# Spreading and pacing the indirect scatters and gathers of the expert layer, and reordering the sync queue at the end of attention

A Trainium2 kernel in raw Bass, reviewed for correctness before it was run.

## The reference

~~~python
import numpy as np
import jax
import jax.numpy as jnp
def _softmax(x, axis=-1):
    return jax.nn.softmax(x, axis=axis)
def _gelu(x):
    return jax.nn.gelu(x, approximate=True)
def _silu(x):
    return jax.nn.silu(x)
def _sigmoid(x):
    return jax.nn.sigmoid(x)
def _layernorm(x, axis=-1, eps=1e-05):
    m = jnp.mean(x, axis=axis, keepdims=True)
    v = jnp.var(x, axis=axis, keepdims=True)
    return (x - m) / jnp.sqrt(v + eps)
def _scatter_add(tgt, idx, src, axis=0):
    return tgt.at[idx].add(src)
def _segment_sum(src, seg, n):
    return jax.ops.segment_sum(src, seg, n)
kernel_name = 'mk_sandwich_d1_jaxref_r4_3895c6'
def setup_inputs(seed: int=0):
    np.random.seed(seed)
    _w = jnp.asarray
    def _L0_attn_setup():
        import jax, jax.numpy as jnp
        import numpy as np
        import math
        B, S, D = (4, 512, 256)
        H = 16
        HD = D // H
        DL = 64
        LAMBDA_DECAY = 0.01
        key = jax.random.key(seed)
        ks = jax.random.split(key, 8)
        sc = lambda fan_in: 1.0 / math.sqrt(fan_in)
        return {'x': jax.random.normal(ks[0], (B, S, D), dtype=jnp.float32), 'W_q': jax.random.normal(ks[1], (D, D), dtype=jnp.float32) * sc(D), 'W_k': jax.random.normal(ks[2], (D, D), dtype=jnp.float32) * sc(D), 'W_v': jax.random.normal(ks[3], (D, D), dtype=jnp.float32) * sc(D), 'W_o': jax.random.normal(ks[4], (D, D), dtype=jnp.float32) * sc(D), 'W_down_kv': jax.random.normal(ks[5], (D, DL), dtype=jnp.float32) * sc(D), 'W_up_k': jax.random.normal(ks[6], (DL, D), dtype=jnp.float32) * sc(DL), 'W_up_v': jax.random.normal(ks[7], (DL, D), dtype=jnp.float32) * sc(DL)}
    _L0_attn_in = _L0_attn_setup()
    def _L0_ffn_setup():
        import jax, jax.numpy as jnp
        import numpy as np
        HIDDEN = 256
        N_ROUTED = 16
        N_SHARED = 2
        TOP_K = 2
        MID_R = HIDDEN // 4
        MID_S = HIDDEN // 2
        key = jax.random.key(seed)
        ks = jax.random.split(key, 8)
        s = 0.02
        return {'x': jax.random.normal(ks[0], (2, 256, HIDDEN), dtype=jnp.float32), 'router_w': jax.random.normal(ks[1], (HIDDEN, N_ROUTED), dtype=jnp.float32) * s, 'wg_r': jax.random.normal(ks[2], (N_ROUTED, HIDDEN, MID_R), dtype=jnp.float32) * s, 'wu_r': jax.random.normal(ks[3], (N_ROUTED, HIDDEN, MID_R), dtype=jnp.float32) * s, 'wd_r': jax.random.normal(ks[4], (N_ROUTED, MID_R, HIDDEN), dtype=jnp.float32) * s, 'wg_s': jax.random.normal(ks[5], (N_SHARED, HIDDEN, MID_S), dtype=jnp.float32) * s, 'wu_s': jax.random.normal(ks[6], (N_SHARED, HIDDEN, MID_S), dtype=jnp.float32) * s, 'wd_s': jax.random.normal(ks[7], (N_SHARED, MID_S, HIDDEN), dtype=jnp.float32) * s}
    _L0_ffn_in = _L0_ffn_setup()
    _d = {'L0_attn_x': _L0_attn_in['x'], 'L0_attn_W_q': _L0_attn_in['W_q'], 'L0_attn_W_k': _L0_attn_in['W_k'], 'L0_attn_W_v': _L0_attn_in['W_v'], 'L0_attn_W_o': _L0_attn_in['W_o'], 'L0_attn_W_down_kv': _L0_attn_in['W_down_kv'], 'L0_attn_W_up_k': _L0_attn_in['W_up_k'], 'L0_attn_W_up_v': _L0_attn_in['W_up_v'], 'L0_ffn_router_w': _L0_ffn_in['router_w'], 'L0_ffn_wg_r': _L0_ffn_in['wg_r'], 'L0_ffn_wu_r': _L0_ffn_in['wu_r'], 'L0_ffn_wd_r': _L0_ffn_in['wd_r'], 'L0_ffn_wg_s': _L0_ffn_in['wg_s'], 'L0_ffn_wu_s': _L0_ffn_in['wu_s'], 'L0_ffn_wd_s': _L0_ffn_in['wd_s']}
    _x0 = _d['L0_attn_x']
    _d['L0_attn_x'] = jax.random.normal(jax.random.fold_in(jax.random.key(seed), 1), (2, 2048, 256), dtype=_x0.dtype)
    del _x0
    return _d
def reference(L0_attn_x, L0_attn_W_q, L0_attn_W_k, L0_attn_W_v, L0_attn_W_o, L0_attn_W_down_kv, L0_attn_W_up_k, L0_attn_W_up_v, L0_ffn_router_w, L0_ffn_wg_r, L0_ffn_wu_r, L0_ffn_wd_r, L0_ffn_wg_s, L0_ffn_wu_s, L0_ffn_wd_s):
    def _L0_attn_ref(x, W_q, W_k, W_v, W_o, W_down_kv, W_up_k, W_up_v):
        import jax, jax.numpy as jnp
        import numpy as np
        import math
        B, S, D = (4, 512, 256)
        H = 16
        HD = D // H
        DL = 64
        LAMBDA_DECAY = 0.01
        b, s, d = x.shape
        q = x @ W_q
        k = x @ W_k
        v = x @ W_v
        latent_kv = (k + v) @ W_down_kv
        k_rec = (latent_kv @ W_up_k).reshape(b, s, H, HD).transpose(0, 2, 1, 3)
        v_rec = (latent_kv @ W_up_v).reshape(b, s, H, HD).transpose(0, 2, 1, 3)
        qh = q.reshape(b, s, H, HD).transpose(0, 2, 1, 3)
        scores = jnp.einsum('bhqd,bhkd->bhqk', qh, k_rec) / math.sqrt(d)
        t = jnp.arange(s, dtype=jnp.float32)
        decay = jnp.exp(-LAMBDA_DECAY * jnp.abs(t[:, None] - t[None, :]))
        scores = scores * decay[None, None, :, :]
        attn = jax.nn.softmax(scores, axis=-1)
        out = jnp.einsum('bhqk,bhkd->bhqd', attn, v_rec)
        out = out.transpose(0, 2, 1, 3).reshape(b, s, d)
        return out @ W_o
    def _L0_ffn_ref(x, router_w, wg_r, wu_r, wd_r, wg_s, wu_s, wd_s):
        import jax, jax.numpy as jnp
        import numpy as np
        HIDDEN = 256
        N_ROUTED = 16
        N_SHARED = 2
        TOP_K = 2
        MID_R = HIDDEN // 4
        MID_S = HIDDEN // 2
        orig_shape = x.shape
        flat = x.reshape(-1, orig_shape[-1])
        gs = jnp.einsum('td,ndm->tnm', flat, wg_s)
        us = jnp.einsum('td,ndm->tnm', flat, wu_s)
        out = jnp.einsum('tnm,nmd->td', jax.nn.silu(gs) * us, wd_s)
        logits = (flat @ router_w).astype(jnp.float32)
        probs = jax.nn.softmax(logits, axis=-1)
        weights, indices = jax.lax.top_k(probs, TOP_K)
        weights = weights / (weights.sum(axis=-1, keepdims=True) + 1e-09)
        weights = weights.astype(x.dtype)
        comb = jnp.sum(jax.nn.one_hot(indices, N_ROUTED, dtype=x.dtype) * weights[..., None], axis=1)
        g = jnp.einsum('td,edm->tem', flat, wg_r)
        u = jnp.einsum('td,edm->tem', flat, wu_r)
        h = jax.nn.silu(g) * u
        h = h * comb[:, :, None]
        out = out + jnp.einsum('tem,emd->td', h, wd_r)
        return out.reshape(orig_shape)
    x = L0_attn_x
    x = x + _layernorm(_L0_attn_ref(_layernorm(x, axis=-1), L0_attn_W_q, L0_attn_W_k, L0_attn_W_v, L0_attn_W_o, L0_attn_W_down_kv, L0_attn_W_up_k, L0_attn_W_up_v), axis=-1)
    x = x + _layernorm(_L0_ffn_ref(_layernorm(x, axis=-1), L0_ffn_router_w, L0_ffn_wg_r, L0_ffn_wu_r, L0_ffn_wd_r, L0_ffn_wg_s, L0_ffn_wu_s, L0_ffn_wd_s), axis=-1)
    return x
_drawn_inputs = setup_inputs
def setup_inputs(seed=0):
    import zlib
    import numpy as np
    out = dict(_drawn_inputs(seed))
    spreads = {}
    factors = {}
    for name, (base, spread) in spreads.items():
        noise = np.random.default_rng([zlib.crc32(name.encode()), seed]).standard_normal(out[name].shape)
        drawn = base * np.exp(spread * noise) if base else spread * noise
        out[name] = jnp.asarray(drawn.astype(out[name].dtype))
    for name, factor in factors.items():
        out[name] = (out[name] * factor).astype(out[name].dtype)
    return out
~~~

## The kernel before

This version passed the check below.

Parts that the change does not touch are left out, as marked.

~~~python
import numpy as np
import concourse.bass as bass
from concourse import mybir
from contextlib import ExitStack
F32 = mybir.dt.float32
U32 = mybir.dt.uint32
I32 = mybir.dt.int32
BF16 = mybir.dt.bfloat16
F32R = mybir.dt.float32r
ALU = mybir.AluOpType
ACT = mybir.ActivationFunctionType
AX = mybir.AxisListType
P = 128
B, S, D = 2, 2048, 256
T = B * S
H, HD = 16, 16
LAT = 64
DECAY = 0.01
KD = D // P
STRIP = 32
KT = S // P
CH = 512
QC = S // CH
CT = CH // P
NB = T // CH
NE, MR = 16, 64
NSH, MS = 2, 128
HT = (NSH * MS + NE * MR) // P
EPT = P // MR
LN_EPS = 1e-5
TOP_EPS = 1e-9
SAFE = 60.0
STACK_ROWS = 6 * HD
STACK_DMAS = 12
TILE_ROWS = 4 * HD
HALVES_DMAS = 16
BF16_ONES = float(np.array([0x3F803F80], np.uint32).view(np.float32)[0])
PRIME = 2
NT = 48
ROWS_X = NE * S
FLAGS = 936
def aligned(at):
    return (at + 31) // 32 * 32
def emit(nc, io):
    ctx = ExitStack()
    with ctx:
        sb = lambda n, s, d=F32: ctx.enter_context(nc.sbuf_tensor(n, s, d))
        given = []
        def sem(n):
            given.append(nc.alloc_semaphore(n))
# ... lines 51 to 65 left out
        ps = ctx.enter_context(nc.psum_tensor("ps", [P, 8, CH], F32))
        dram = lambda n, s: nc.dram_tensor(n, s, F32, kind="Internal").ap()
        attn_dram = dram("attn_dram", [T, D])
        halves_dram = nc.dram_tensor("halves_dram", [4, B * H, HD, 2, S], F32, kind="Internal").ap()
        xs_dram = [dram(f"xs_dram{b}", [ROWS_X, D]) for b in range(B)]
        y_dram = [dram(f"y_dram{b}", [NT * P, D]) for b in range(B)]
        parts_dram = nc.dram_tensor("parts_dram", [4, 3, B * H, HD, S], BF16, kind="Internal").ap()
# ... lines 73 to 79 left out
        with nc.If(beyond == 1):
# ... lines 81 to 83 left out
            common["sem"] = lambda n: nc.alloc_semaphore("s_" + n)
# ... lines 85 to 95 left out
def chunk_at(c):
    return slice(c * CH, (c + 1) * CH) if isinstance(c, int) else bass.ds(c * CH, CH)
def store_parts(sp, parts_dram, part, rows, cols, which, done):
    for a in range(2):
        dst = parts_dram[2 * which + a].rearrange("i h d s -> i (h d) s")[:, rows, cols]
        sp.dma_start(dst.rearrange("i r s -> r i s"), part[:, which, a]).then_inc(done, 16)
def load_stack(sp, stack, parts_dram, m, par, done):
    for kind in range(4):
        src = parts_dram[kind].rearrange("i h d s -> i (h d) s")[:, bass.ds(m * HD, HD)]
        for pt, row, count in ((0, 0, 3), (1, 3, 2), (2, 5, 1)):
            parts = src[pt:pt + 1].to_broadcast([count, HD, S]) if kind < 2 else src[0:count]
            sp.dma_start(stack[row * HD:(row + count) * HD, par, kind, :], parts).then_inc(done, 16)
def store_halves(sp, halves_dram, part, rows, c, which, done):
    at = (c % 2) * (S // 2) + (c // 2) * CH if which == 0 else c * CH
    cols = slice(at, at + CH) if isinstance(at, int) else bass.ds(at, CH)
    for a in range(2):
        dst = halves_dram[2 * which + a].rearrange("h d i s -> (h d) i s")[rows, :, cols]
        sp.dma_start(dst, part[:, which, a]).then_inc(done, 16)
def load_halves(sp, K_st, Q_st, halves_dram, m, par, done):
    for a in range(2):
        keys = halves_dram[2 + a].rearrange("h d i s -> (h d) i s")[bass.ds(m * HD, HD)]
        queries = halves_dram[a].rearrange("h d i s -> (h d i) s")[bass.ds(m * 2 * HD, 2 * HD)]
        for g in range(2):
            for i in range(2):
                at = g * TILE_ROWS + 2 * HD * i
                src = keys[:, i:i + 1, :].to_broadcast([HD, 2, S])
                sp.dma_start(K_st[at:at + 2 * HD, par, a, :].bitcast(F32), src).then_inc(done, 16)
                src = queries[:, g * (S // 2):(g + 1) * (S // 2)]
                sp.dma_start(Q_st[at:at + 2 * HD, par, a, :].bitcast(F32), src).then_inc(done, 16)
def prologue(nc, io, sem, ident, xT, V_all, decay, small, w_qk, w_unit, K_st, Q_st, work, ps, halves_dram, **_):
    w_k = carve(work, 0, KD, D)
# ... lines 127 to 159 left out
    with nc.Block() as block:
# ... lines 161 to 204 left out
        def _(dve):
# ... lines 206 to 227 left out
            for n in range(NB):
                dve.wait_ge(x_in[n % 4], 16 * (n // 4 + 1))
                for j in range(CT):
                    i = nc.vector.bn_stats(bn[:, n, j], xin[:, n % 4, j])
                i.then_inc(stats, 1)
                dve.wait_ge(stats, n + 1)
                for j in range(CT):
                    i = nc.vector.bn_aggr(mv[:, n, j], bn[:, n, j])
                i.then_inc(aggr, 1)
                dve.wait_ge(aggr, n + 1)
                nc.vector.tensor_scalar(neg_mean[:, n], mv[:, n, :, 0], -1.0, None, ALU.mult)
                nc.vector.tensor_scalar(ve[:, n], mv[:, n, :, 1], LN_EPS, None, ALU.add).then_inc(var_eps, 1)
                if n == 1:
                    dve.wait_ge(eff_ps, 1)
# ... lines 242 to 326 left out
def attention(nc, sem, ident, xT, V_all, decay, small, w_qk, w_unit, K_st, Q_st, work, ps, attn_dram, halves_dram, first_block, **_):
# ... lines 328 to 340 left out
    FALL, RISE = 0, 1
    ACC = 6
# ... lines 343 to 348 left out
    NSTEP = KT
    HALF = S // 2
    NHALF = 2 * NSTEP
    NPAIR = B * H // 2
    PPU = P // HD // 2
    SCALE = 1.0 / D ** 0.5
    PREPS = 2 * (NPAIR - PPU)
# ... lines 356 to 388 left out
    with nc.Block() as block:
        @block.sync
        def _(sp):
            def store_att(it):
                wait(sp, "att_sb", 2 * it + 2)
                dst = attn_dram.rearrange("(b t p) (u d) -> b u p t d", b=B, p=P, d=2 * HD)
                sp.dma_start(dst[bass.ds(it // (H // 2), 1), bass.ds(it % (H // 2), 1)].rearrange("b u p t d -> p (b u t) d"), att).then_inc(s_["att_out"], 16)
            def pair(it, prep, first, last):
                for par in range(2):
                    n = it * 2 + par
                    end = last and par
                    if par == 1 and prep:
                        for which in range(2):
                            wait(sp, "prep_sb", 2 * it + which + 1)
                            store_halves(sp, halves_dram, part, bass.ds((it // PPU + 1) * P, P), it % PPU, which, s_[f"out{which}"])
                    if not end:
                        wait(sp, "sc_ps", n * NHALF)
                        if not first or par:
                            for which in range(2):
                                wait(sp, f"out{which}", (it + par) // PPU * (32 * QC))
                        load_halves(sp, K_st, Q_st, halves_dram, n + 1, 1 - par, s_[f"stk{1 - par}"])
                    if par == 0 and not first:
                        store_att(it - 1)
                    if end:
                        wait(sp, "att_out", 16 * H // 2)
                        wait(sp, "w", NPAIR - PPU)
                        wait(sp, "proj_ps", PREPS)
                        wait(sp, "prep_sb", PREPS)
                        first_block["sync"](sp)
                        wait(sp, "sc_ps", n * NHALF)
                        first_block["weights"](sp, 0)
            pairs(sp, pair)
            wait(sp, "sc_ps", B * H * NHALF)
            first_block["weights"](sp, 1)
            store_att(NPAIR - 1)
            first_block["next_block"](sp)
        @block.gpsimd
        def _(pool):
            first_block["gpsimd_start"](pool)
            prime(pool, "vg", "w", "att_out", "stk0", "stk1", "out0", "out1")
            def values(m, par):
                nc.gpsimd.tensor_copy(Vg[:, par, :, 0:HD], V_all[:, bass.ds(m, 1)].rearrange("p o k d -> p (o k) d")).then_inc(s_["vg"], 1)
            def weights(half):
                nc.gpsimd.tensor_copy(w_unit[:, :, :, :], w_qk[:, :, :, bass.ds(half * P, P)]).then_inc(s_["w"], 1)
            nc.gpsimd.memset(Vg, 0.0).then_inc(vg_set, 1)
            pool.wait_ge(vg_set, 1)
            nc.gpsimd.memset(Vg.rearrange("p a k c -> p (a k) c")[:, :, HD:HD + 1], 1.0).then_inc(vg_set, 1)
            pool.wait_ge(vg_set, 2)
            values(0, 0)
            def pair(it, prep, first, last):
                for par in range(2):
                    n = it * 2 + par
                    if par == 0 and prep:
                        wait(pool, "proj_ps", 2 * it)
# ... lines 443 to 446 left out
                    else:
                        wait(pool, "prep_sb", PREPS)
                        nc.gpsimd.tensor_tensor(after_bd, bound[:, 0:1], bound[:, 1:2], ALU.mult)
                        nc.gpsimd.partition_all_reduce(bound_all, bound, P, bass.bass_isa.ReduceOp.max).then_inc(bd_all, 1)
                        first_block["first_factors"](pool, 0)
                        first_block["second_factors"](pool, 0)
            pairs(pool, pair)
        @block.vector
        def _(dve):
# ... lines 456 to 490 left out
            def set_flag():
                dve.wait_ge(bd_all, 1)
                nc.vector.tensor_tensor(bound_new[:, 0:1], bound_all[:, 0:1], bound_all[:, 1:2], ALU.mult).then_inc(bd_link, 1)
                dve.wait_ge(bd_link, 1)
                nc.vector.tensor_scalar(flags[:, 0:1], bound_new[:, 0:1], SAFE, None, ALU.is_gt).then_inc(flag, 1)
            def pair(it, prep, first, last):
                for par in range(2):
# ... lines 498 to 622 left out
def prologue_shifted(nc, io, sem, ident, xT, V_all, decay, small, w_qk, w_unit, stack, part, work, ps, parts_dram, **_):
# ... lines 624 to 656 left out
    with nc.Block() as block:
# ... lines 658 to 708 left out
        def _(dve):
# ... lines 710 to 735 left out
            for n in range(NB):
                dve.wait_ge(x_in[n % 4], 16 * (n // 4 + 1))
                for j in range(CT):
                    i = nc.vector.bn_stats(bn[:, n, j], xin[:, n % 4, j])
                i.then_inc(stats, 1)
                dve.wait_ge(stats, n + 1)
                for j in range(CT):
                    i = nc.vector.bn_aggr(mv[:, n, j], bn[:, n, j])
                i.then_inc(aggr, 1)
                dve.wait_ge(aggr, n + 1)
                nc.vector.tensor_scalar(neg_mean[:, n], mv[:, n, :, 0], -1.0, None, ALU.mult)
                nc.vector.tensor_scalar(ve[:, n], mv[:, n, :, 1], LN_EPS, None, ALU.add).then_inc(var_eps, 1)
                if n == 1:
                    dve.wait_ge(eff_ps, 1)
# ... lines 750 to 834 left out
def attention_shifted(nc, sem, ident, xT, V_all, decay, small, w_qk, w_unit, stack, part, work, ps, attn_dram, parts_dram, first_block, **_):
# ... lines 836 to 854 left out
    QL, QU, KL, KU = range(4)
    ACC = 6
# ... lines 857 to 863 left out
    NSTEP = KT
    HALF = S // 2
    NHALF = 2 * NSTEP
    NPAIR = B * H // 2
    PPU = P // HD // 2
    ROWS = 6 * HD
    SCALE = 1.0 / D ** 0.5
# ... lines 871 to 907 left out
    with nc.Block() as block:
        @block.sync
        def _(sp):
            def store_att(it):
                wait(sp, "att_sb", 2 * it + 2)
                dst = attn_dram.rearrange("(b t p) (u d) -> b u p t d", b=B, p=P, d=2 * HD)
                sp.dma_start(dst[bass.ds(it // (H // 2), 1), bass.ds(it % (H // 2), 1)].rearrange("b u p t d -> p (b u t) d"), att).then_inc(s_["att_out"], 16)
            def shift_rows(m, par):
                wait(sp, "mx_link", 4 * (m + 1))
# ... lines 917 to 921 left out
            def pair(it, prep, first, last):
                for par in range(2):
# ... lines 924 to 932 left out
                        store_att(it - 1)
                    if end:
                        wait(sp, "att_out", 16 * H // 2)
                        wait(sp, "w", NPAIR - PPU)
                        wait(sp, "proj_ps", 2 * (NPAIR - PPU))
                        wait(sp, "prep_sb", 2 * (NPAIR - PPU))
                        first_block["sync"](sp)
                        wait(sp, "sc_ps", n * NHALF)
                        first_block["weights"](sp, 0)
                    if par == 0 and prep:
                        for which in range(2):
                            wait(sp, "prep_sb", 2 * it + which + 1)
                            store_parts(sp, parts_dram, part, bass.ds((it // PPU + 1) * P, P), chunk_at(it % PPU), which, s_[f"out{which}"])
                    if not end:
                        guarded(sp, it + par, lambda: shift_rows(n + 1, 1 - par), {"mx_rows": 6 * 16})
            pairs(sp, pair)
            wait(sp, "sc_ps", B * H * NHALF)
            first_block["weights"](sp, 1)
            store_att(NPAIR - 1)
            first_block["next_block"](sp)
        @block.gpsimd
        def _(pool):
            first_block["gpsimd_start"](pool)
            prime(pool, "dg", "bd_all", "vg", "w", "att_out", "stk0", "stk1", "out0", "out1", "mx_rows")
            def values(m, par):
                nc.gpsimd.tensor_copy(Vg[:, par, :, 0:HD], V_all[:, bass.ds(m, 1)].rearrange("p o k d -> p (o k) d")).then_inc(s_["vg"], 1)
            def weights(half):
                nc.gpsimd.tensor_copy(w_unit[:, :, :, :], w_qk[:, :, :, bass.ds(half * P, P)]).then_inc(s_["w"], 1)
            def bounds(slot):
                wait(pool, "bd", slot + 1)
                nc.gpsimd.tensor_tensor(after_bd, bound[:, 0:1], bound[:, 1:2], ALU.mult)
                nc.gpsimd.partition_all_reduce(bound_all, bound, P, bass.bass_isa.ReduceOp.max).then_inc(s_["bd_all"], 1)
            bounds(0)
            wait(pool, "bd_all", 1)
            nc.gpsimd.memset(Vg, 0.0).then_inc(vg_set, 1)
            pool.wait_ge(vg_set, 1)
            nc.gpsimd.memset(Vg.rearrange("p a k c -> p (a k) c")[:, :, HD:HD + 1], 1.0).then_inc(vg_set, 1)
            pool.wait_ge(vg_set, 2)
# ... lines 971 to 996 left out
        def _(dve):
            first_block["vector_start"](dve)
            prime(dve, *"proj_free prep_link prep_sb o_sb rden_sb att_sb d_sb mx_mul mx_red mx_all mx_neg mx_link mx_part z_add bd bd_link flag".split())
            def prepare(c, which, k, bank):
                at = slice(c * CH, (c + 1) * CH) if isinstance(c, int) else bass.ds(c * CH, CH)
                pt = part[:, which]
                wait(dve, "prep_sb", k)
# ... lines 1004 to 1017 left out
            def set_flag(slot):
# ... lines 1019 to 1021 left out
                at = flags[:, slot:slot + 1] if isinstance(slot, int) else flags[:, bass.ds(slot, 1)]
                nc.vector.tensor_scalar(at, bound_new[:, 0:1], SAFE, None, ALU.is_gt).then_inc(s_["flag"], 1)
            def normalise(m, par):
                wait(dve, "pv_done", (m + 1) * NSTEP)
# ... lines 1026 to 1043 left out
            def maxima(m, par, bank):
# ... lines 1045 to 1054 left out
                wait(dve, "mx_all", m + 1)
                nc.vector.tensor_scalar(mneg[:, 0:KT], mneg[:, 0:KT], -1.0, None, ALU.mult).then_inc(s_["mx_neg"], 1)
                wait(dve, "mxT_ps", m + 1)
                if not isinstance(m, int) or m:
# ... lines 1059 to 1238 left out
def layer(nc, io, sem, ident, xT, V_all, decay, small, w_qk, w_unit, stack, part, work, ps, attn_dram, xs_dram, y_dram, attend, **rest):
    SG, SU, DOWN, GU, TR, R = 0, 1, (2, 3), (4, 7), 5, 6
# ... lines 1241 to 1281 left out
    aT, hid_s = carve(work, 15360, KD, CH), carve(work, 16384, NSH, CH)
    yg = [xT[:, par, 0:CT * 2 * D].rearrange("p (j i d) -> p j i d", j=CT, i=2) for par in range(2)]
    tail = part[:, :, :, :, :].rearrange("p a b i c -> p (a b i c)").bitcast(F32)
    y, xn0, x1b = (carve(tail, i * CT * D, CT, D) for i in range(3))
    xn = [xn0, x1b]
    AFTER_ATT = 1088
# ... lines 1288 to 1303 left out
    put_sb, get_sb, tab_sb = sem("f_put_sb"), sem("f_get_sb"), sem("f_tab_sb")
    put_done = [sem(f"put_done{i}") for i in range(2)]
    sg_ps, su_ps, silu_sb, hid_sb, sd_ps, zs_sb = (sem("f_" + n) for n in ("sg_ps", "su_ps", "silu_sb", "hid_sb", "sd_ps", "zs_sb"))
    xs_in = [sem(f"xs_in{i}") for i in range(3)]
    tr_ps, tr_sb, gu_ps, gate_sb, wb_sb, hr_sb, hT_ps, hT_sb, dn_ps, y_done = (sem("f_" + n) for n in (
        "tr_ps", "tr_sb", "gu_ps", "gate_sb", "wb_sb", "hr_sb", "hT_ps", "hT_sb", "dn_ps", "y_done"))
    y_out = [sem(f"y_out{i}") for i in range(2)]
    yg_in = [sem(f"yg_in{i}") for i in range(2)]
    first_sb, sum_sb, ve3, rs3, sh3, zn_sb, res_sb = (sem("f_" + n) for n in ("first_sb", "sum_sb", "ve3", "rs3", "sh3", "zn_sb", "res_sb"))
    out_done = [sem(f"out_done{i}") for i in range(2)]
    def need(eng, s, v):
        if v > 0:
            eng.wait_ge(s, v)
    by_block = lambda ap: ap.rearrange("(n j p) d -> p n j d", j=CT, p=P)
    a_dram = by_block(attn_dram)
    x_dram = by_block(io["L0_attn_x"].rearrange("b s d -> (b s) d"))
    out_dram = by_block(io["out"].rearrange("b s d -> (b s) d"))
    tiles_at = lambda n: slice(n * CT, (n + 1) * CT)
    x1_of = lambda r: x1b if r == 0 else x1[:, tiles_at(r), :]
    NP = NT // 2
    ORDER = [("T1", 1), ("LA", 2), ("EX", 0), ("KX", 0), ("Y", 1), ("TP", 0, 0), ("TP", 0, 1), ("RK", 0), ("U", 0, 0), ("PL", 0), ("CA", 0),
             ("S1", 1), ("U", 0, 1), ("N1", 1, 0), ("N1", 1, 1), ("LX", 2), ("H", 0, 0), ("S2", 1), ("H", 0, 1), ("N2", 1)]
    ORDER += [("SC", 0, j) for j in range(CT)]
    for r in (1, 2):
        ORDER += [("T1", r + 1), ("LA", r + 2), ("D", r - 1, 0), ("Y", r + 1), ("Z", r - 1, 0), ("T2", r), ("D", r - 1, 1), ("S1", r + 1),
                  ("LG", r), ("Z", r - 1, 1), ("N1", r + 1, 0), ("N1", r + 1, 1), ("LX", r + 2), ("U", r, 0), ("EX", r), ("U", r, 1), ("S2", r + 1),
                  ("TP", r, 0), ("TP", r, 1), ("H", r, 0), ("RK", r), ("H", r, 1), ("N2", r + 1), ("PL", r), ("CA", r)]
        ORDER += [("SC", r, j) for j in range(CT)]
    ORDER += [("T2", 3), ("T1", 4), ("LA", 5), ("LG", 3), ("D", 2, 0), ("EX", 3), ("Z", 2, 0), ("Y", 4), ("D", 2, 1), ("TP", 3, 0), ("TP", 3, 1),
              ("RK", 3), ("Z", 2, 1), ("S1", 4), ("PL", 3), ("SC", 3, 0), ("N1", 4, 0), ("N1", 4, 1), ("LX", 5), ("SC", 3, 1)]
    ORDER += [("T1", 5), ("LA", 6), ("S2", 4), ("U", 3, 0), ("TB", 0, 0), ("Y", 5), ("N2", 4), ("SC", 3, 2), ("H", 3, 0), ("T2", 4), ("U", 3, 1), ("S1", 5),
              ("TB", 0, 1), ("TB", 0, 2), ("LG", 4), ("N1", 5, 0), ("N1", 5, 1), ("LX", 6), ("SC", 3, 3), ("H", 3, 1), ("TB", 0, 3), ("EX", 4), ("D", 3, 0), ("S2", 5),
              ("Z", 3, 0), ("FE", 0), ("D", 3, 1), ("TP", 4, 0), ("TP", 4, 1), ("Z", 3, 1), ("RK", 4), ("N2", 5), ("PL", 4), ("CA", 4)]
    ORDER += [("SC", 4, j) for j in range(CT)]
    for r, i in ((5, -1), (6, 5)):
        ORDER += [("T1", r + 1), ("LA", r + 2), ("P", 0, i), ("T2", r), ("FR", 0, 2 * r - 10), ("P", 0, i + 1), ("LG", r), ("Y", r + 1), ("EX", r), ("FR", 0, 2 * r - 9),
                  ("P", 0, i + 2), ("S1", r + 1), ("P", 0, i + 3), ("TP", r, 0), ("N1", r + 1, 0), ("P", 0, i + 4),
                  ("TP", r, 1), ("RK", r), ("N1", r + 1, 1), ("LX", r + 2), ("P", 0, i + 5), ("PL", r), ("S2", r + 1), ("CA", r), ("N2", r + 1)]
        ORDER += [("SC", r, j) for j in range(CT)]
    ORDER += [("T2", 7), ("P", 0, 11), ("LG", 7), ("P", 0, 12), ("EX", 7), ("P", 0, 13), ("TP", 7, 0), ("P", 0, 14), ("TP", 7, 1), ("RK", 7), ("P", 0, 15), ("PL", 7)]
    ORDER += [("SC", 7, j) for j in range(CT)]
    ORDER += [("P", 0, 16), ("TB", 1, 0), ("P", 0, 17), ("TB", 1, 1), ("P", 0, 18), ("TB", 1, 2), ("P", 0, 19), ("TB", 1, 3), ("P", 0, 20), ("FR", 1, 0), ("P", 0, 21),
              ("FR", 1, 1), ("P", 0, 22), ("FR", 1, 2), ("P", 0, 23), ("FE", 1), ("FR", 1, 3), ("U", 4, 0), ("P", 0, 24), ("H", 4, 0), ("P", 0, 25), ("U", 4, 1)]
    behind = {i: [] for i in range(-1, NP + 2)}
    behind[-1] += [("H", 4, 1)]
    behind[0] += [("D", 4, 0), ("Z", 4, 0)]
    behind[1] += [("D", 4, 1), ("Z", 4, 1)]
    behind[-1] += [("GA", 0), ("GA", 1)]
    for n, i in enumerate((5, 9, 13, 16)):
        for k in range(4):
            behind[i + k].append(("SM", n, k))
        behind[i + 4] += [("ST", n, 0)]
        behind[i + 5] += [("ST", n, 1), ("F3", n)]
        if n < 2:
            behind[i + 5].append(("GA", n + 2))
        behind[i + 6].append(("N3", n, 0))
        behind[i + 7].append(("N3", n, 1))
        behind[i + 8].append(("AD", n))
    for i in range(-1, NP + 2):
        ORDER += [("P", 1, i)] + behind[i]
    sums = lambda n: [("SM", n, k) for k in range(4)]
    stats = lambda n: [("ST", n, 0), ("ST", n, 1)]
    norm = lambda n: [("N3", n, 0), ("N3", n, 1)]
    ORDER += [("GA", 4), ("GA", 5), ("U", 5, 0), ("H", 5, 0), ("U", 5, 1), ("H", 5, 1), ("U", 6, 0), ("D", 5, 0), ("D", 5, 1), ("Z", 5, 0), ("Z", 5, 1), ("U", 6, 1)]
    ORDER += sums(4) + [("H", 6, 0)] + stats(4) + [("F3", 4), ("GA", 6), ("U", 7, 0), ("H", 6, 1), ("D", 6, 0)] + norm(4) + [("D", 6, 1), ("Z", 6, 0), ("Z", 6, 1), ("U", 7, 1)]
    ORDER += sums(5) + [("H", 7, 0), ("AD", 4)] + stats(5) + [("F3", 5), ("GA", 7), ("H", 7, 1), ("D", 7, 0), ("D", 7, 1)] + norm(5) + [("Z", 7, 0), ("Z", 7, 1)]
    ORDER += sums(6) + [("AD", 5)] + stats(6) + [("F3", 6)] + norm(6)
    ORDER += sums(7) + stats(7) + [("F3", 7), ("AD", 6)] + norm(7) + [("AD", 7)]
    uses = {"T1": (T1, T1 + 1), "Y": (Y, Y + 1), "T2": (T2, T2 + 1), "LG": (LG,), "RK": (RK,)}
    sequence = [(0, u) for u in range(RK)]
    for what, n, *_ in ORDER:
        sequence += [(n, u) for u in uses.get(what, ())]
    turn = {ru: i for i, ru in enumerate(sequence)}
    PAIRED = turn[(6, T1)]
    def up_banks(r, h):
        if h == 0 or r == 4:
            return SG, SU
        return (GU[0], DOWN[0]) if r < 4 else GU
    def down_banks(r):
        return (SG, SU) if r <= 4 else (TR, R) if r == 6 else DOWN
    def copies(i):
        return sum(u < LG for _, u in sequence[:i])
    def copied(eng, r, use):
        eng.wait_ge(r_cp, copies(turn[(r, use)] + 1))
    def taken(eng, i):
        need(eng, r_cp, copies(i))
        need(eng, r_dv, i - copies(i))
    def bank_of(i):
        if i < RK:
            return R
        return (R, TR if i < PAIRED else SG)[i % 2]
    def load_attention(sp, m):
        need(sp, r_ps, turn[(m - 1, T1 + 1)] + 1 if m else 0)
        if m == 4:
            sp.wait_ge(*att_stored)
        sp.dma_start(at_in, a_dram[:, m]).then_inc(a_in, 16)
    def load_x(sp, m):
        need(sp, x1_sb, m)
        sp.dma_start(x_in, x_dram[:, m]).then_inc(xr_in, 16)
    def router(pe, r, use):
        i = turn[(r, use)]
        taken(pe, i - 1 if i > RK and i != PAIRED else i)
        if i == PAIRED:
            pe.wait_ge(zs_sb, 2 * 4)
        bank = ps[:, bank_of(i)]
        if use == T1:
            pe.wait_ge(a_in, r * 16 + 16)
        if use == Y:
            copied(pe, r, T1 + 1)
        if use == T2:
            pe.wait_ge(xn_sb, r + 1)
        if use == LG:
            copied(pe, r, T2 + 1)
        if use == RK:
            pe.wait_ge(both_sb, r + 1)
        if use < Y:
            for j in range(CT):
                m = nc.tensor.transpose(bank[:, j * P:(j + 1) * P], at_in[:, j, use * P:(use + 1) * P], ident[:, :])
        elif use < T2:
            for j in range(2):
                at = (2 * (use - Y) + j) * P
                for k in range(KD):
                    m = nc.tensor.matmul(bank[:, j * D:(j + 1) * D], aT[:, k, at:at + P], w_o[:, k], start=k == 0, stop=k == KD - 1)
        elif use < LG:
            k = use - T2
            for j in range(CT):
# ... lines 1430 to 1465 left out
    def second_norm(act, r):
# ... lines 1467 to 1469 left out
        if r >= 2:
            act.wait_ge(put_done[r % 2], 128 * (r // 2))
        for j in range(CT):
            i_ = nc.scalar.activation(xn[r % 2][:, j], x1_of(r)[:, j], ACT.Identity, bias=shift2[:, j:j + 1], scale=rstd[1][:, j:j + 1])
# ... lines 1474 to 1523 left out
    def logits_less_max(dve, r):
        bank = ps[:, bank_of(turn[(r, LG)]), 0:CT * NE].rearrange("p (j e) -> p j e", j=CT)
        dve.wait_ge(r_ps, turn[(r, LG)] + 1)
        link(dve, nc.vector.tensor_reduce(lmax, bank, AX.X, ALU.max))
        need(dve, ex_sb, r)
# ... lines 1529 to 1561 left out
    def place(dve, r):
        bank = ps[:, bank_of(turn[(r, RK)])]
        dve.wait_ge(r_ps, turn[(r, RK)] + 1)
        if r % 4 == 3:
            link(dve, nc.vector.tensor_copy(load_of, bank[:, CT * NE:(CT + 1) * NE]))
# ... lines 1567 to 1620 left out
    def rows_of_tokens(dve, b):
# ... lines 1622 to 1624 left out
        link(dve, nc.vector.tensor_tensor(last, last, over, ALU.mult))
        nc.vector.tensor_tensor(get_at[:, at], gap, last, ALU.add).then_inc(get_sb, 1)
    def sync_first(sp):
        load_attention(sp, 0)
# ... lines 1629 to 1639 left out
    CONSTANTS = 8 * 16
# ... lines 1641 to 1685 left out
    def first_norm_and_sum(dve, r):
        first_norm(dve, r)
        first_sum(dve, r)
    first_block = dict(sync=sync_first, next_block=sync_next, weights=sync_weights, gpsimd_start=gpsimd_start, gpsimd=gpsimd_first,
                       vector_start=nothing, vector=vector_first, tensor_start=nothing, tensor=tensor_first,
                       scalar_start=nothing, scalar=scalar_first, constants=constants_in, router=router, copy_out=copy_out,
                       first_statistics=first_statistics, first_norm=first_norm_and_sum, second_statistics=second_statistics,
                       second_norm=second_norm, first_factors=first_factors, second_factors=second_factors, T1=T1, Y=Y, T2=T2, LG=LG)
    att_stored = attend(nc=nc, io=io, sem=sem, ident=ident, xT=xT, V_all=V_all, decay=decay, small=small, w_qk=w_qk, w_unit=w_unit,
                        stack=stack, part=part, work=work, ps=ps, attn_dram=attn_dram, first_block=first_block, **rest)
    def pair_no(b, i):
        return b * NP + i
    PAIRS = B * NP
    with nc.Block() as block:
        @block.sync
        def _(sp):
            rows = {}
            def fetch(b, i):
                if not 0 <= i < NP:
                    return
                g = pair_no(b, i)
# ... lines 1707 to 1712 left out
                if i == 0:
                    for par in range(2):
                        sp.wait_ge(put_done[par], 128 * 2 * (b + 1))
                need(sp, tr_ps, g - 2)
                for a in range(2):
                    sp.dma_start(xs[:, g % 3, a], xs_dram[b][bass.ds(rows[i % 2][a], P), :]).then_inc(xs_in[g % 3], 16)
            def keep(b, i):
                if not 0 <= i < NP:
                    return
                g = pair_no(b, i)
                sp.wait_ge(y_done, g + 1)
                sp.dma_start(y_dram[b][2 * i * P:2 * (i + 1) * P, :].rearrange("(a p) d -> p a d", p=P), y_sb[:, g % 2]).then_inc(y_out[g % 2], 16)
            def store(n):
                sp.wait_ge(res_sb, n + 1)
                sp.dma_start(out_dram[:, n], res[n % 2]).then_inc(out_done[n % 2], 16)
            for what, n, *at in ORDER:
                if what == "LA" and n < NB:
                    load_attention(sp, n)
                elif what == "LX" and n < NB:
                    load_x(sp, n)
                elif what == "FE":
                    for i in range(3):
                        fetch(n, i)
                elif what == "P":
                    if at[0] >= 0:
                        fetch(n, at[0] + 3)
                    keep(n, at[0] - 2)
                elif what == "AD":
                    store(n)
            for par in range(2):
                sp.wait_ge(out_done[par], 16 * NB // 2)
        @block.gpsimd
        def _(pool):
            def scatter(r, j):
                if j == 0:
                    pool.wait_ge(zero_in, 16 * B)
                    pool.wait_ge(put_sb, r + 1)
                    pool.wait_ge(xn_sb, r + 1)
                for i in range(2):
                    at = put_at[:, r * CT + j, i:i + 1]
                    nc.gpsimd.indirect_dma_start(xs_dram[r // 4], bass.IndirectOffsetOnAxis(ap=at, axis=0), xn[r % 2][:, j], None).then_inc(put_done[r % 2], 16)
            def gather(n):
                b = n // 4
                if n % 4 == 0:
                    pool.wait_ge(get_sb, b + 1)
                    for par in range(2):
                        pool.wait_ge(y_out[par], 16 * NP // 2 * (b + 1))
                need(pool, sum_sb, 2 * (n - 1))
                for j in range(CT):
                    for i in range(2):
                        at = get_at[:, n * CT + j, i:i + 1]
                        nc.gpsimd.indirect_dma_start(yg[n % 2][:, j, i], None, y_dram[b], bass.IndirectOffsetOnAxis(ap=at, axis=0)).then_inc(yg_in[n % 2], 16)
            def third_factors(n):
                pool.wait_ge(ve3, n + 1)
                need(pool, zn_sb, n)
                nc.gpsimd.tensor_tensor(rstd[2], var[2], mhalf, ALU.pow).then_inc(rs3, 1)
                pool.wait_ge(rs3, n + 1)
                nc.gpsimd.tensor_tensor(shift3, neg_mean3, rstd[2], ALU.mult).then_inc(sh3, 1)
            for what, n, *at in ORDER:
                if what == "S1":
                    first_factors(pool, n)
                elif what == "S2":
                    second_factors(pool, n)
                elif what == "SC":
                    scatter(n, at[0])
                elif what == "GA":
                    gather(n)
                elif what == "F3":
                    third_factors(n)
        @block.scalar
        def _(act):
            experts = {}
            def silu(r, h):
                if r == 0 and h == 0:
                    act.wait_ge(*att_stored)
                act.wait_ge(sg_ps, 2 * r + h + 1)
                need(act, hid_sb, 2 * (r - 1) + h + 1 if r else 0)
                nc.scalar.activation(gate_s[h], ps[:, up_banks(r, h)[0]], ACT.Silu).then_inc(silu_sb, 1)
            def keep_sums(r, half):
                act.wait_ge(sd_ps, 2 * r + half + 1)
                dst = zs[:, r * CT + 2 * half:r * CT + 2 * half + 2]
                nc.scalar.copy(dst, ps[:, down_banks(r)[half]].rearrange("p (j d) -> p j d", j=2)).then_inc(zs_sb, 1)
            def slot(b, i):
                if 0 <= i < NP:
                    g = pair_no(b, i)
                    act.wait_ge(gu_ps, g + 1)
                    need(act, hr_sb, g - 1)
                    gates = ps[:, GU[g % 2], 0:2 * P].rearrange("p (a i m) -> p a i m", a=2, i=2)[:, :, 0]
                    nc.scalar.activation(gate_r[:, g % 2], gates, ACT.Silu).then_inc(gate_sb, 1)
# ... lines 1802 to 1804 left out
                    if i % 2 == 0:
                        _, values = nc.values_load_multi_w_load_instructions(exp_tab[0:1, b, 2 * i:2 * i + 4], engines=[mybir.EngineType.Activation],
                                                                             min_val=0, max_val=(NE - 1) * 2 * MR)
                        experts[i], experts[i + 1] = values[1], values[3]
                    need(act, dn_ps, g - 1)
                    nc.scalar.copy(w_b[MR:P, g % 2], w_dr[MR:P, bass.ds(experts[i] * 2, D)]).then_inc(wb_sb, 1)
                if 0 <= i - 2 < NP:
                    g = pair_no(b, i - 2)
                    act.wait_ge(dn_ps, g + 1)
                    need(act, y_out[g % 2], 16 * (g // 2))
                    nc.scalar.copy(y_sb[:, g % 2], ps[:, DOWN[0]:DOWN[1] + 1, 0:D]).then_inc(y_done, 1)
            def third_norm(n, half):
# ... lines 1817 to 1821 left out
                if half:
                    i_.then_inc(zn_sb, 1)
            for what, n, *at in ORDER:
                if what in ("T1", "Y", "T2"):
                    for use in uses[what]:
                        copy_out(act, n, use)
                elif what == "EX":
                    exps(act, n)
                elif what == "KX":
                    keep_x1(act, n)
                elif what == "N2":
                    second_norm(act, n)
                elif what == "U":
# ... lines 1835 to 1944 left out
        def _(dve):
# ... lines 1946 to 1967 left out
            def add_result(n, i, half):
                if i == 0 and half == 0:
                    dve.wait_ge(yg_in[n % 2], 128 * (n // 2 + 1))
                    dve.wait_ge(zs_sb, 2 * n + 2)
                if i:
                    dve.wait_ge(first_sb, 2 * n + half + 1)
                for j in (2 * half, 2 * half + 1):
                    t = n * CT + j
                    i_ = nc.vector.scalar_tensor_tensor(zs[:, t], yg[n % 2][:, j, i], wts[:, t, i:i + 1], zs[:, t], ALU.mult, ALU.add)
                i_.then_inc(sum_sb if i else first_sb, 1)
            def third_sums(n):
                dve.wait_ge(sum_sb, 2 * n + 2)
                need(dve, sh3, n)
                for j in range(CT):
# ... lines 1982 to 2049 left out
_INS = ["L0_attn_x", "L0_attn_W_q", "L0_attn_W_k", "L0_attn_W_v", "L0_attn_W_o", "L0_attn_W_down_kv", "L0_attn_W_up_k",
        "L0_attn_W_up_v", "L0_ffn_router_w", "L0_ffn_wg_r", "L0_ffn_wu_r", "L0_ffn_wd_r", "L0_ffn_wg_s", "L0_ffn_wu_s",
        "L0_ffn_wd_s"]
def constants():
# ... lines 2054 to 2061 left out
    route = np.concatenate([pack(above).view(np.float32), pack(np.ones((P, P))).view(np.float32), np.tile(line, (P, 1)).astype(np.float32)], axis=1)
    out = {"c_ident": np.eye(P), "c_decay": decay, "c_diag": np.stack([diag, diag.T]), "c_route": route, "c_zero": np.zeros((P, D))}
    return {k: np.ascontiguousarray(v, dtype=np.float32) for k, v in out.items()}
def kernel(**inputs):
# ... lines 2066 to 2071 left out
    for name, a in [(n, _np.ascontiguousarray(inputs[n])) for n in _INS] + list(constants().items()):
        arrays[f"in_{name}"] = a
        io[name] = nc.dram_tensor(f"in_{name}", a.shape, _mybir.dt.from_np(a.dtype), kind="ExternalInput").ap()
    io["out"] = nc.dram_tensor("out_0", (B, S, D), _mybir.dt.float32, kind="ExternalOutput").ap()
# ... lines 2076 to 2079 left out
~~~

## The change

The GpSimd queue should no longer issue long bursts of indirect DMAs that hold up the small norm factors queued behind them. The scatters of chunks 0, 1, 4 and 5 are each split into two halves placed at different points of `ORDER`. The gathers of the first batch are issued one tile at a time between the expert pairs of the second batch, and `few_calls` keeps one such call in flight. The sums and norms of chunks 0 to 3 move slightly later to match, and the sync queue starts the next chunk's loads before it waits for the last attention store.

~~~diff
--- before.py
+++ after.py
@@ -419,10 +419,10 @@
                         first_block["weights"](sp, 0)
             pairs(sp, pair)
             wait(sp, "sc_ps", B * H * NHALF)
             first_block["weights"](sp, 1)
+            first_block["next_block"](sp)
             store_att(NPAIR - 1)
-            first_block["next_block"](sp)
         @block.gpsimd
         def _(pool):
             first_block["gpsimd_start"](pool)
             prime(pool, "vg", "w", "att_out", "stk0", "stk1", "out0", "out1")
@@ -947,10 +947,10 @@
                         guarded(sp, it + par, lambda: shift_rows(n + 1, 1 - par), {"mx_rows": 6 * 16})
             pairs(sp, pair)
             wait(sp, "sc_ps", B * H * NHALF)
             first_block["weights"](sp, 1)
+            first_block["next_block"](sp)
             store_att(NPAIR - 1)
-            first_block["next_block"](sp)
         @block.gpsimd
         def _(pool):
             first_block["gpsimd_start"](pool)
             prime(pool, "dg", "bd_all", "vg", "w", "att_out", "stk0", "stk1", "out0", "out1", "mx_rows")
@@ -1321,53 +1321,50 @@
     tiles_at = lambda n: slice(n * CT, (n + 1) * CT)
     x1_of = lambda r: x1b if r == 0 else x1[:, tiles_at(r), :]
     NP = NT // 2
     ORDER = [("T1", 1), ("LA", 2), ("EX", 0), ("KX", 0), ("Y", 1), ("TP", 0, 0), ("TP", 0, 1), ("RK", 0), ("U", 0, 0), ("PL", 0), ("CA", 0),
-             ("S1", 1), ("U", 0, 1), ("N1", 1, 0), ("N1", 1, 1), ("LX", 2), ("H", 0, 0), ("S2", 1), ("H", 0, 1), ("N2", 1)]
-    ORDER += [("SC", 0, j) for j in range(CT)]
+             ("S1", 1), ("U", 0, 1), ("N1", 1, 0), ("N1", 1, 1), ("LX", 2), ("H", 0, 0), ("S2", 1), ("H", 0, 1), ("N2", 1), ("SC", 0, 0), ("SC", 0, 1)]
     for r in (1, 2):
         ORDER += [("T1", r + 1), ("LA", r + 2), ("D", r - 1, 0), ("Y", r + 1), ("Z", r - 1, 0), ("T2", r), ("D", r - 1, 1), ("S1", r + 1),
-                  ("LG", r), ("Z", r - 1, 1), ("N1", r + 1, 0), ("N1", r + 1, 1), ("LX", r + 2), ("U", r, 0), ("EX", r), ("U", r, 1), ("S2", r + 1),
-                  ("TP", r, 0), ("TP", r, 1), ("H", r, 0), ("RK", r), ("H", r, 1), ("N2", r + 1), ("PL", r), ("CA", r)]
-        ORDER += [("SC", r, j) for j in range(CT)]
-    ORDER += [("T2", 3), ("T1", 4), ("LA", 5), ("LG", 3), ("D", 2, 0), ("EX", 3), ("Z", 2, 0), ("Y", 4), ("D", 2, 1), ("TP", 3, 0), ("TP", 3, 1),
+                  ("SC", r - 1, 2), ("SC", r - 1, 3), ("LG", r), ("Z", r - 1, 1), ("N1", r + 1, 0), ("N1", r + 1, 1), ("LX", r + 2), ("U", r, 0), ("EX", r), ("U", r, 1), ("S2", r + 1),
+                  ("TP", r, 0), ("TP", r, 1), ("H", r, 0), ("RK", r), ("H", r, 1), ("N2", r + 1), ("PL", r), ("CA", r), ("SC", r, 0), ("SC", r, 1)]
+    ORDER += [("SC", 2, 2), ("SC", 2, 3), ("T2", 3), ("T1", 4), ("LA", 5), ("LG", 3), ("D", 2, 0), ("EX", 3), ("Z", 2, 0), ("Y", 4), ("D", 2, 1), ("TP", 3, 0), ("TP", 3, 1),
               ("RK", 3), ("Z", 2, 1), ("S1", 4), ("PL", 3), ("SC", 3, 0), ("N1", 4, 0), ("N1", 4, 1), ("LX", 5), ("SC", 3, 1)]
     ORDER += [("T1", 5), ("LA", 6), ("S2", 4), ("U", 3, 0), ("TB", 0, 0), ("Y", 5), ("N2", 4), ("SC", 3, 2), ("H", 3, 0), ("T2", 4), ("U", 3, 1), ("S1", 5),
               ("TB", 0, 1), ("TB", 0, 2), ("LG", 4), ("N1", 5, 0), ("N1", 5, 1), ("LX", 6), ("SC", 3, 3), ("H", 3, 1), ("TB", 0, 3), ("EX", 4), ("D", 3, 0), ("S2", 5),
-              ("Z", 3, 0), ("FE", 0), ("D", 3, 1), ("TP", 4, 0), ("TP", 4, 1), ("Z", 3, 1), ("RK", 4), ("N2", 5), ("PL", 4), ("CA", 4)]
-    ORDER += [("SC", 4, j) for j in range(CT)]
+              ("Z", 3, 0), ("FE", 0), ("D", 3, 1), ("TP", 4, 0), ("TP", 4, 1), ("Z", 3, 1), ("RK", 4), ("N2", 5), ("PL", 4), ("CA", 4), ("SC", 4, 0), ("SC", 4, 1)]
     for r, i in ((5, -1), (6, 5)):
         ORDER += [("T1", r + 1), ("LA", r + 2), ("P", 0, i), ("T2", r), ("FR", 0, 2 * r - 10), ("P", 0, i + 1), ("LG", r), ("Y", r + 1), ("EX", r), ("FR", 0, 2 * r - 9),
-                  ("P", 0, i + 2), ("S1", r + 1), ("P", 0, i + 3), ("TP", r, 0), ("N1", r + 1, 0), ("P", 0, i + 4),
-                  ("TP", r, 1), ("RK", r), ("N1", r + 1, 1), ("LX", r + 2), ("P", 0, i + 5), ("PL", r), ("S2", r + 1), ("CA", r), ("N2", r + 1)]
-        ORDER += [("SC", r, j) for j in range(CT)]
-    ORDER += [("T2", 7), ("P", 0, 11), ("LG", 7), ("P", 0, 12), ("EX", 7), ("P", 0, 13), ("TP", 7, 0), ("P", 0, 14), ("TP", 7, 1), ("RK", 7), ("P", 0, 15), ("PL", 7)]
+                  ("P", 0, i + 2), ("S1", r + 1), ("SC", r - 1, 2), ("SC", r - 1, 3), ("P", 0, i + 3), ("TP", r, 0), ("N1", r + 1, 0), ("P", 0, i + 4),
+                  ("TP", r, 1), ("RK", r), ("N1", r + 1, 1), ("LX", r + 2), ("P", 0, i + 5), ("PL", r), ("S2", r + 1), ("CA", r), ("N2", r + 1), ("SC", r, 0), ("SC", r, 1)]
+    ORDER += [("SC", 6, 2), ("SC", 6, 3), ("T2", 7), ("P", 0, 11), ("LG", 7), ("P", 0, 12), ("EX", 7), ("P", 0, 13), ("TP", 7, 0), ("P", 0, 14), ("TP", 7, 1), ("RK", 7), ("P", 0, 15), ("PL", 7)]
     ORDER += [("SC", 7, j) for j in range(CT)]
     ORDER += [("P", 0, 16), ("TB", 1, 0), ("P", 0, 17), ("TB", 1, 1), ("P", 0, 18), ("TB", 1, 2), ("P", 0, 19), ("TB", 1, 3), ("P", 0, 20), ("FR", 1, 0), ("P", 0, 21),
               ("FR", 1, 1), ("P", 0, 22), ("FR", 1, 2), ("P", 0, 23), ("FE", 1), ("FR", 1, 3), ("U", 4, 0), ("P", 0, 24), ("H", 4, 0), ("P", 0, 25), ("U", 4, 1)]
     behind = {i: [] for i in range(-1, NP + 2)}
     behind[-1] += [("H", 4, 1)]
     behind[0] += [("D", 4, 0), ("Z", 4, 0)]
     behind[1] += [("D", 4, 1), ("Z", 4, 1)]
-    behind[-1] += [("GA", 0), ("GA", 1)]
-    for n, i in enumerate((5, 9, 13, 16)):
+    behind[NP + 2] = []
+    for n, i in enumerate((6, 10, 14, 18)):
+        for j in range(CT):
+            behind[4 * n + j - 1].append(("GA", n, j))
         for k in range(4):
             behind[i + k].append(("SM", n, k))
         behind[i + 4] += [("ST", n, 0)]
         behind[i + 5] += [("ST", n, 1), ("F3", n)]
-        if n < 2:
-            behind[i + 5].append(("GA", n + 2))
         behind[i + 6].append(("N3", n, 0))
         behind[i + 7].append(("N3", n, 1))
         behind[i + 8].append(("AD", n))
     for i in range(-1, NP + 2):
         ORDER += [("P", 1, i)] + behind[i]
+    gathers = lambda n: [("GA", n, j) for j in range(CT)]
     sums = lambda n: [("SM", n, k) for k in range(4)]
     stats = lambda n: [("ST", n, 0), ("ST", n, 1)]
     norm = lambda n: [("N3", n, 0), ("N3", n, 1)]
-    ORDER += [("GA", 4), ("GA", 5), ("U", 5, 0), ("H", 5, 0), ("U", 5, 1), ("H", 5, 1), ("U", 6, 0), ("D", 5, 0), ("D", 5, 1), ("Z", 5, 0), ("Z", 5, 1), ("U", 6, 1)]
-    ORDER += sums(4) + [("H", 6, 0)] + stats(4) + [("F3", 4), ("GA", 6), ("U", 7, 0), ("H", 6, 1), ("D", 6, 0)] + norm(4) + [("D", 6, 1), ("Z", 6, 0), ("Z", 6, 1), ("U", 7, 1)]
-    ORDER += sums(5) + [("H", 7, 0), ("AD", 4)] + stats(5) + [("F3", 5), ("GA", 7), ("H", 7, 1), ("D", 7, 0), ("D", 7, 1)] + norm(5) + [("Z", 7, 0), ("Z", 7, 1)]
+    ORDER += gathers(4) + gathers(5) + [("U", 5, 0), ("H", 5, 0)] + behind[NP + 2] + [("U", 5, 1), ("H", 5, 1), ("U", 6, 0), ("D", 5, 0), ("D", 5, 1), ("Z", 5, 0), ("Z", 5, 1), ("U", 6, 1)]
+    ORDER += sums(4) + [("H", 6, 0)] + stats(4) + [("F3", 4)] + gathers(6) + [("U", 7, 0), ("H", 6, 1), ("D", 6, 0)] + norm(4) + [("D", 6, 1), ("Z", 6, 0), ("Z", 6, 1), ("U", 7, 1)]
+    ORDER += sums(5) + [("H", 7, 0), ("AD", 4)] + stats(5) + [("F3", 5)] + gathers(7) + [("H", 7, 1), ("D", 7, 0), ("D", 7, 1)] + norm(5) + [("Z", 7, 0), ("Z", 7, 1)]
     ORDER += sums(6) + [("AD", 5)] + stats(6) + [("F3", 6)] + norm(6)
     ORDER += sums(7) + stats(7) + [("F3", 7), ("AD", 6)] + norm(7) + [("AD", 7)]
     uses = {"T1": (T1, T1 + 1), "Y": (Y, Y + 1), "T2": (T2, T2 + 1), "LG": (LG,), "RK": (RK,)}
     sequence = [(0, u) for u in range(RK)]
@@ -1742,27 +1739,35 @@
             for par in range(2):
                 sp.wait_ge(out_done[par], 16 * NB // 2)
         @block.gpsimd
         def _(pool):
+            def few_calls(done, k):
+                k -= 1
+                if k >= 0:
+                    n = k // (2 * CT)
+                    pool.wait_ge(done[n % 2], 16 * (2 * CT * (n // 2) + k % (2 * CT) + 1))
             def scatter(r, j):
                 if j == 0:
                     pool.wait_ge(zero_in, 16 * B)
                     pool.wait_ge(put_sb, r + 1)
                     pool.wait_ge(xn_sb, r + 1)
                 for i in range(2):
+                    few_calls(put_done, 2 * CT * r + 2 * j + i)
                     at = put_at[:, r * CT + j, i:i + 1]
                     nc.gpsimd.indirect_dma_start(xs_dram[r // 4], bass.IndirectOffsetOnAxis(ap=at, axis=0), xn[r % 2][:, j], None).then_inc(put_done[r % 2], 16)
-            def gather(n):
+            def gather(n, j):
                 b = n // 4
-                if n % 4 == 0:
+                if n % 4 == 0 and j == 0:
                     pool.wait_ge(get_sb, b + 1)
                     for par in range(2):
                         pool.wait_ge(y_out[par], 16 * NP // 2 * (b + 1))
-                need(pool, sum_sb, 2 * (n - 1))
-                for j in range(CT):
-                    for i in range(2):
-                        at = get_at[:, n * CT + j, i:i + 1]
-                        nc.gpsimd.indirect_dma_start(yg[n % 2][:, j, i], None, y_dram[b], bass.IndirectOffsetOnAxis(ap=at, axis=0)).then_inc(yg_in[n % 2], 16)
+                if j == 0:
+                    need(pool, sum_sb, 2 * (n - 1))
+                for i in range(2):
+                    if n < 4:
+                        few_calls(yg_in, 2 * CT * n + 2 * j + i)
+                    at = get_at[:, n * CT + j, i:i + 1]
+                    nc.gpsimd.indirect_dma_start(yg[n % 2][:, j, i], None, y_dram[b], bass.IndirectOffsetOnAxis(ap=at, axis=0)).then_inc(yg_in[n % 2], 16)
             def third_factors(n):
                 pool.wait_ge(ve3, n + 1)
                 need(pool, zn_sb, n)
                 nc.gpsimd.tensor_tensor(rstd[2], var[2], mhalf, ALU.pow).then_inc(rs3, 1)
@@ -1775,9 +1780,9 @@
                     second_factors(pool, n)
                 elif what == "SC":
                     scatter(n, at[0])
                 elif what == "GA":
-                    gather(n)
+                    gather(n, at[0])
                 elif what == "F3":
                     third_factors(n)
         @block.scalar
         def _(act):
~~~

## The check

The check is the build for the chip, then a run in the instruction-level simulator with its race detector on. The run must end, and the outputs must be finite and agree with the reference within bounds. The ways it can end:

A. it passes
B. a data race: two accesses to the same memory (SBUF, PSUM or DRAM) that nothing orders, a PSUM bank conflict among them
C. a semaphore race: a wait that different increments can meet, or an increment or clear that is not ordered with a wait and can change what the wait sees
D. deadlock or hang: instructions wait on each other for ever, whether the build finds the cycle, the simulator stops, or the run times out
E. NaN or inf turns up in an output or on the way
F. wrong values: finite, but they differ from the reference by more than the check allows
G. a read of memory that was never written or still holds another tile's data, or an access out of bounds
H. the build refuses the kernel: no space, an operand or instruction that the hardware rules do not allow, or a check of the builder such as low-precision accumulation
I. the chip stops the program with an error

## The review, before the run

**Pacing counts.** `few_calls(done, k)` waits for call k-1. Each chunk issues 2·CT = 8 calls of 16, on the semaphore of its parity.
- k=8: call 7, n=0, `done[0] >= 128`.
- k=16: call 15, n=1, `done[1] >= 128`.
- k=17: call 16, n=2, `done[0] >= 16*(8+0+1) = 144`.

Each value equals exactly what has been issued on that semaphore, and k=0 skips the wait. The Trainium skill's DMA page warns that two DMAs in flight on one semaphore can fill each other's count. Here only one call is in flight, so each threshold has one meaning. Gathers with n ≥ 4 stay unpaced, as before. Chunks 4 and 5 use different parities, and chunks 6 and 7 wait for earlier sums.

**Scatter coverage.** All four j appear once and in rising order for every r. For r = 0, 1, 4 and 5 the second half is in the next loop trip. For r = 2 and 6 it opens the following list. Chunks 3 and 7 are complete as before. The waits at `j == 0` cover later j because the Pool queue is in order.

**Reuse of xn.** `second_norm` for r waits `put_done[r % 2] >= 128 * (r // 2)`. N2 r+1 therefore needs all of SC r-1. `("SC", r-1, 2)` and `("SC", r-1, 3)` follow S1 r+1 and precede S2 r+1 and N2 r+1. N2 4 needs SC 2, whose second half now opens the preceding list. `put_at` has a column per tile, so late halves read intact indices. FE 0 needs SC 0 to 3, FE 1 needs SC 4 to 7, and both come later in `ORDER`.

**Gathers.** GA n,j sits at `behind[4*n+j-1]`, slots -1 to 14. GA 2,0 at slot 7 needs `sum_sb >= 2`, given by SM 0,3 at slot 9. Pool stalls there, but DVE needs nothing later from Pool to reach it, because chunks 0 and 1 are already issued. GA 3,0 at slot 11 needs `sum_sb >= 4`, from SM 1,3 at slot 13. F3 0 is also in slot 11 but is appended earlier, so ACT's N3 0 at slot 12 gets `sh3`. F3 1 is at slot 15, after GA 3,3 at slot 14. GA 5 needs 8 (SM 3,3, slot 21), GA 6 needs 10 and GA 7 needs 12, all earlier in `ORDER`. The `sum_sb` wait at j=0 still protects `yg[n % 2]` from overwrite.

**y_dram.** GA 0,0 still waits for 192 on both `y_out`. keep(0,23) runs at P 0 25, before slot -1.

**Schedule indices.** For n=3, i=18, `i + 8` is 26 = NP+2. That key is created, and its list (AD 3) is emitted after H 5,0, before N3 4. F3 n follows N3 n-1 by two slots, and AD n precedes N3 n+1. The router uses keep their relative order, so `turn` and the banks are unchanged.

**Sync reorder, least trusted.** `next_block` no longer follows the `att_sb` wait inside `store_att`, and the body of `sync_next` is not shown. T1 0 and LX 0 are absent from `ORDER` and LA resumes at 2, so it appears to load chunk 1. Those loads wait on `r_ps` and `x1_sb`, produced by chunk 0's work inside attention. The visible waits for the last store are in `silu` and in `load_attention` for m=4, both later, so no cycle appears. `at_in` and `x_in` already hold chunk 0 during the last head, so they do not cover live attention data. Chunk 1 is in batch 0, whose stores were waited for with `att_out >= 16 * H // 2`, while the last store writes batch 1. A hidden load into a buffer still read after `sc_ps` would be a race.

**Numerics.** Operations and accumulation order are the same. Shapes and offsets of the indirect calls are unchanged.

A 85, B 6, C 2, D 4, E 0, F 1, G 1, H 1, I 0.

Forecast: A

## The result

The version passed the check. It also gave the right result on a Trainium2 chip.

## An earlier try

An earlier version of this change failed with a semaphore race:

~~~text
SemaphoreRace: Pool (I-6487) waits for semaphore $162 put_done0 >= 16, which can be met by Pool (I-6481) (incremented it to 16) and also by Pool (I-6484) (incremented it to 32): on hardware the wait may pass after either.
~~~

From that version to this one:

~~~diff
--- before.py
+++ after.py
@@ -1735,19 +1735,19 @@
                         fetch(n, at[0] + 3)
                     keep(n, at[0] - 2)
                 elif what == "AD":
                     store(n)
             for par in range(2):
                 sp.wait_ge(out_done[par], 16 * NB // 2)
         @block.gpsimd
         def _(pool):
             def few_calls(done, k):
-                k -= 2
+                k -= 1
                 if k >= 0:
                     n = k // (2 * CT)
                     pool.wait_ge(done[n % 2], 16 * (2 * CT * (n // 2) + k % (2 * CT) + 1))
             def scatter(r, j):
                 if j == 0:
                     pool.wait_ge(zero_in, 16 * B)
                     pool.wait_ge(put_sb, r + 1)
                     pool.wait_ge(xn_sb, r + 1)
                 for i in range(2):
~~~

## Which parts matter

Each of these was run through the same check:

- the change without its part at lines 423 to 952 (from `store_att(NPAIR - 1)`) of the kernel before: passed the check

## Why

**Pacing waits.** This is the place that an earlier try decides. `few_calls` waits on a partial count of a semaphore that eight calls per chunk share, so a threshold can be met by the wrong call if a call beyond those it counts is in flight.

With `k -= 1`, call k waits for call k-1. The threshold `16 * (2 * CT * (n // 2) + k % (2 * CT) + 1)` is then everything issued on that semaphore so far: 16 for k=1, 128 for k=8 and k=16 (on parity 0 and 1), 144 for k=17. Only the completion of the last issued call can meet it.

With `k -= 2` the check failed. A threshold of 16 on `put_done0` arises only at k=2, which is r=0, j=1, i=0. There calls 0 and 1 may both be outstanding, and the report says that either can meet `>= 16`. The Trainium skill's page "DMA: Bandwidth & Descriptors" gives the hardware side: each engine adds its own +1, so two DMAs in flight on one semaphore can fill each other's count.

The kernel before could have eight calls in flight per chunk and passed; its printed waits on them are on whole totals, as in `act.wait_ge(put_done[r % 2], 128 * (r // 2))`. Those remain. The gathers with n ≥ 4 stay unpaced and are safe in the same way: `dve.wait_ge(yg_in[n % 2], 128 * (n // 2 + 1))` needs all eight, and `need(pool, sum_sb, 2 * (n - 1))` holds back the next gather of that parity until those rows are summed.

**Order of the split scatters.** `few_calls` assumes that calls are issued in rising order. `ORDER` keeps it: `("SC", r - 1, 2), ("SC", r - 1, 3)` comes before `("SC", r, 0)` in each trip, and the halves of r=2 and r=6 open the next list. If `("SC", r, 0)` stood first on the Pool queue, its first `few_calls` wait would be for call 8r-1, which the same queue issues only later, so Pool would wait on itself (not run). If the second half of r=2 were lost, N2 4 would never see `put_done[0] >= 256` (not run).

**Reuse of xn.** Chunk r+1 overwrites the buffer of chunk r-1. The ACT wait quoted above asks for all of that chunk's calls, and the late halves stand before N2 r+1 in `ORDER`.

**Gathers between the pairs.** GA 2,0 is at slot 7 and needs `sum_sb >= 2`; SM 0,3 is at slot 9. GA 3,0 is at slot 11 and needs `sum_sb >= 4`; SM 1,3 is at slot 13. Pool can therefore stall, but the sums it waits for use gathers of chunks 0 and 1, issued by slot 6. F3 0 precedes GA 3,0 in slot 11, because `behind` is filled with n=0 first. Putting GA 3,0 ahead would leave ACT's N3 0 waiting for factors queued behind a stalled gather; whether that closes a cycle depends on unprinted lines (not run).

**The list at NP+2.** AD 3 falls at 18 + 8 = 26, outside `range(-1, NP + 2)`. `behind[NP + 2] = []` and its explicit emission keep that store; without the emission the final `out_done` wait could not reach 64 on parity 1 (not run).

**Sync order.** The change without this reorder also passed, so both orders are accepted. The last pair is it=15, which writes batch 1 (15 // 8). Batch 0's stores are waited for by `wait(sp, "att_out", 16 * H // 2)`, and chunk 4's load is held back by `sp.wait_ge(*att_stored)`. What `next_block` itself loads is not printed.

The runs do not show what the pacing gains, nor whether the rest would pass without it.

## On a chip

By the skill's DMA page a semaphore on silicon climbs as each engine's data lands; the one-call-in-flight form does not depend on that order. This version was also right on a Trainium2 chip, which settles correctness for that run; no time was shown.

## The review in hindsight

The forecast was right. The step that decided it was "Each value equals exactly what has been issued on that semaphore", worked out at k=8, 16 and 17, with "Here only one call is in flight, so each threshold has one meaning". That is exactly the property the earlier try lacked: with `k -= 2` the value at k=2 is 16 while 32 has been issued.

The review placed least trust in the sync reorder, for the honest reason that its body is not printed. The run without that part passed as well, so the reorder neither caused nor cured anything in the check.

One step is thin: "DVE needs nothing later from Pool to reach it". It considers the gathers only, and the vector engine's work for the pairs is mostly unprinted. The passing run bears it out.

## What to carry to other kernels

When a wait is added on a partial count of a semaphore shared by several DMAs, compute the threshold and the total already issued at that point. If more has been issued than the threshold counts, and a counted DMA may still be in flight, the wait can be met by the wrong DMA, as the try with two calls in flight showed. Waits on a whole group's total tolerate many calls in flight, provided the next group on that semaphore cannot start first. When such calls are also spread through a schedule, check that they are still issued in the order the counting assumes.
